# A change to a kernel

A Trainium2 kernel in raw Bass. Each change is traced through the code before it is run; then its result is given, and at the end why.

## The inputs

The reference program's inputs, by name, type and shape:

~~~text
L0_attn_a_u: float32 [16, 256, 128]
L0_attn_a_A_log: float32 [64]
L0_attn_a_D: float32 [128]
L0_attn_a_C_re: float32 [128, 64]
L0_attn_a_C_im: float32 [128, 64]
L0_attn_a_log_dt: float32 [128]
L0_attn_b_W_attn: float32 [768, 128]
L0_attn_b_W_proj: float32 [128, 512]
L0_ffn_Wg: float32 [128, 8]
L0_ffn_bg: float32 [8]
L0_ffn_W1: float32 [8, 128, 256]
L0_ffn_b1: float32 [8, 256]
L0_ffn_W2: float32 [8, 256, 128]
L0_ffn_b2: float32 [8, 128]
~~~

## The kernel

This version passes the check below. Parts that the changes do not touch are left out, as marked.

~~~python
import math
from contextlib import ExitStack
from dataclasses import dataclass
import numpy as np
import concourse.bass as bass
from concourse import mybir
F32 = mybir.dt.float32
F16 = mybir.dt.float16
U32 = mybir.dt.uint32
I32 = mybir.dt.int32
ALU = mybir.AluOpType
ACT = mybir.ActivationFunctionType
AX_X = mybir.AxisListType.X
P = 128
BATCH, SEQ, D = 16, 256, 128
HALVES = SEQ // P
TILES = BATCH * HALVES
STATES = 64
EXPERTS, HIDDEN = 8, 256
HBLK = HIDDEN // P
HEADS, SETS = 16, 4
HD = D // HEADS
EPS = 1e-5
FREQ = 2 * SEQ
BANK = 512
QUARTER = 64
QUARTERS = SEQ // QUARTER
GROUPS = D // 4
# ... lines 29 to 31 left out
CONV_TILES = CONV_BATCHES * HALVES
FFN_TILES = 4
FFN_CHUNKS = TILES // FFN_TILES
CH = FFN_TILES * P
# ... lines 36 to 51 stand in the diff
WSCALE = 64.0
WG_SCALE = 1024.0
W_MIN, W_MAX, B1_MAX = 2.0 ** -3, 2.0 ** 7, 2.0 ** 13
B2_SCALE = 4.0
# ... lines 56 to 60 left out
ROWS = 2 * LANES * HD
def dft_constants():
# ... lines 63 to 67 left out
    cos_last = cos[:P].copy()
# ... lines 69 to 72 left out
    sin_packed = sin.copy()
# ... lines 74 to 78 left out
    def by_sample(m):
        return np.ascontiguousarray(m.T.reshape(HALVES, P, m.shape[0]).transpose(1, 0, 2)).astype(np.float32)
# ... lines 81 to 98 left out
def build_in(nc, dr, out, ctx):
    def sb(name, shape, dt=F32, of=ctx):
        return of.enter_context(nc.sbuf_tensor(name, shape, dt))
    def sem(name):
        return ctx.enter_context(nc.semaphore(name))
    psum = ctx.enter_context(nc.psum_tensor("psum", [P, 8 * BANK], F32))
    def bank(n):
        return psum[:, n * BANK:(n + 1) * BANK]
# ... lines 107 to 115 left out
    normed = sb("normed", [P, TILES, D])
# ... lines 117 to 121 left out
    eye = sb("eye", [P, P])
# ... lines 123 to 128 left out
    w2 = sb("w2_parts", [P, 2, EXPERTS * HBLK, D], F16)
    b2, b2_parts = sb("b2", [EXPERTS, D]), sb("b2_parts", [COMB_ROWS, CH], F16)
    eye_half = sb("eye_half", [P, P], F16)
    wqkv = sb("wqkv", [P, (SETS + 2) * D])
    wqkv_parts = sb("wqkv_parts", [P, 2, SETS + 2, D], F16)
    wproj = sb("wproj", [P, SETS, D])
# ... lines 135 to 142 left out
    with ExitStack() as own:
        w1_whole = sb("w1_whole", [P, EXPERTS, HIDDEN], of=own)
        w2_whole = sb("w2_whole", [P, EXPERTS * HBLK, D], of=own)
        b2_whole = sb("b2_whole", [COMB_ROWS, CH], of=own)
        tap_cols = sb("tap_in", [P, 2 * 2 * GROUPS + QUARTER + 1], of=own)
        skip_d = sb("skip_d", [1, D], of=own)
        folded = sb("folded", [P, 2, 2, BANK], of=own)
# ... lines 150 to 156 left out
        tap_rows = sb("tap_rows", [P, GROUPS // LANES, 2 * QUARTER], of=own)
        ktap = sb("ktap", [P, HALVES, D], of=own)
        khat = sb("khat", [P, 5, D], of=own)
        prod = sb("prod", [P, 2, 4, BANK], of=own)
        yhat = sb("yhat", [P, 2, 4, BANK], of=own)
    with ExitStack() as own:
        at_x = sb("at_x", [P, 2, 2, SEQ], F16, of=own)
# ... lines 164 to 179 stand in the diff
    with ExitStack() as own:
        hidden_whole = sb("hidden_whole", [P, HRING, HBLK, CH], of=own)
        gen_w1 = sb("gen_w1", [P, EXPERTS, HIDDEN], of=own)
        gen_w2 = sb("gen_w2", [P, EXPERTS * HBLK, D], of=own)
    with ExitStack() as own:
        gen_xt = sb("gen_xt", [P, SEQ], of=own)
        gen_qk = sb("gen_qk", [P, SETS + 1, SEQ], of=own)
        gen_v = sb("gen_v", [P, HALVES, D], of=own)
        q_h, k_h = sb("gen_q_head", [HD, SETS, SEQ], of=own), sb("gen_k_head", [HD, SEQ], of=own)
        v_h = sb("gen_v_head", [P, HALVES, HD], of=own)
# ... lines 190 to 195 left out
        o_h = sb("gen_out", [P, SETS * HALVES, HD], of=own)
        gen_tok, gen_rows = sb("gen_out_tokens", [P, SETS * D], of=own), sb("gen_out_rows", [P, SETS * P], of=own)
    BH = BATCH * HEADS
    kept_x = nc.dram_tensor("kept_x", [P, TILES, D], F32, kind="Internal").ap()
    scratch = nc.dram_tensor("qk_parts", [2, ROWS, QUADS, SETS + 2, SEQ], F16, kind="Internal").ap()
    dq = nc.dram_tensor("gen_q", [BH, SETS, HD, SEQ], F32, kind="Internal").ap()
    dk = nc.dram_tensor("gen_k", [BH, HD, SEQ], F32, kind="Internal").ap()
    dv = nc.dram_tensor("gen_v_rows", [BH, SEQ, HD], F32, kind="Internal").ap()
    do = nc.dram_tensor("gen_o", [BH, SETS, SEQ, HD], F32, kind="Internal").ap()
# ... lines 205 to 208 left out
    s_cols, s_small, s_forward, s_taps, s_inverse, s_w1, s_w2, s_expw, s_attw = (sem(n) for n in (
        "landed_tap_cols", "landed_small", "landed_forward", "landed_taps", "landed_inverse", "landed_w1", "landed_w2",
        "landed_expert_rows", "landed_attn_weights"))
    s_x = [sem(f"landed_x{i}") for i in range(CONV_CHUNKS)]
    s_kept, s_stored = sem("kept_x_stored"), sem("out_stored")
# ... lines 214 to 221 left out
    def new_norm(tag):
        return Norm(*(sem(f"{tag}_{n}") for n in ("bn_stats", "bn_aggr", "var_eps", "rstd", "normed")))
    conv_norm, expert_norm, mixed_norm = new_norm("conv"), new_norm("expert"), new_norm("mixed")
    half_ready = sem("minus_half_set")
    dt_ready, z_ready, leaped, weight_zeroed, weight_ready, gridded, gridded_too, powered, tapped = (sem(n) for n in (
        "neg_a_dt", "z_ready", "leaped", "weight_zeroed", "weight_ready", "gridded", "gridded_by_gpsimd", "powered",
        "tapped"))
    ktap_copied, khat_up, khat_copied = sem("ktap_copied"), sem("khat_up"), sem("khat_copied")
    ktap_moved, skip_added = sem("ktap_moved"), sem("skip_added")
    rows_first, rows_second, taps_turned = sem("first_tap_rows"), sem("second_tap_rows"), sem("taps_turned")
    scaled, high_cut, w1_low, w2_low, qkv_low = (sem(n) for n in (
        "weights_scaled", "high_cut", "w1_low_cut", "w2_low_cut", "qkv_low_cut"))
    wg_high, wg_cut, logits_begun = sem("wg_high_cut"), sem("wg_cut"), sem("logits_begun")
    b2_scaled, b2_high, b2_cut = sem("b2_scaled"), sem("b2_high_cut"), sem("b2_cut")
    transformed, multiplied, combined, inverted, conv_out = (sem(n) for n in (
        "transformed", "multiplied", "combined", "inverted", "conv_out"))
    conv_negated, offset_ready, mean_negated, route_offset, conv_normed, fold_first, summed_up, differed = (sem(n) for n in (
        "conv_mean_negated", "offset_ready", "mean_negated", "route_offset", "conv_normed_by_scalar", "first_folded", "fold_sums", "fold_differences"))
    xt_up, xt_copied, xt_high, xt_low, logit_up, routed, gap_exp = (sem(n) for n in (
        "xt_up", "xt_copied", "xt_high", "xt_low", "logits_up", "routed", "gap_exp"))
    combt_up, combt_copied, base_up, based = (sem(n) for n in ("comb_t_up", "comb_t_copied", "base_up", "based"))
    last_down, last_accum = sem("last_expert_down"), sem("last_expert_accumulated")
    hid_up, relued, low_first, low_second, down_up, accum = (sem(n) for n in (
        "hidden_up", "relued", "low_first_half", "low_second_half", "down_up", "accumulated"))
    STEPS = 13
    STACK = 2 * 2 * LANES * 16
    ranged, range_up, counted, count_up, judged = (sem(n) for n in (
        "weight_ranged", "weight_range_up", "counted", "count_up", "judged"))
    zeroed, at_up, at_high, at_low, qkv_up, hi_done, lo_done, v_up, v_copied = (sem(n) for n in (
        "v_zeroed", "at_x_up", "at_x_high", "at_x_low", "qkv_up", "qk_high", "qk_low", "v_up", "v_copied"))
    s_parts = [sem(f"parts_stored{i}") for i in range(2)]
    s_stack = [sem(f"stack_landed{i}") for i in range(2)]
    scored, exped, masked, weighed = (sem(n) for n in (
        "scored", "exped", "masked", "weighed"))
    turned, inverted_den, o_normed, rows_up, in_count, projected, attn_done = (sem(n) for n in (
        "out_turned", "den_inverted", "out_normed", "rows_turned", "range_counted", "projected", "attn_done"))
    g_stream, g_weights = sem("gen_stream_landed"), sem("gen_weights_landed")
    g_pe, g_act, g_dve, g_dma = (sem(n) for n in ("gen_tensor", "gen_scalar", "gen_vector", "gen_dma"))
    l_in, l_p, l_v, l_t, l_a, l_out = (sem(n) for n in (
        "loop_loads", "loop_tensor", "loop_vector", "loop_inverse", "loop_scalar", "loop_stores"))
    IN, PEN, VN, AN, OUTN = 16 * (2 + HALVES), 3, 5, 2, 16 * SETS
# ... lines 263 to 272 left out
    first = Experts(0, False, stream, mixed, hidden_first, hidden_parts_first, w1, w2)
# ... lines 274 to 313 left out
    def gpsimd_conv_offset(e, ch):
        tiles = slice(ch * CONV_TILES, (ch + 1) * CONV_TILES)
        e.tensor_scalar(offset[:, tiles], meanvar[:, tiles, 0], -1.0, None, ALU.mult).then_inc(conv_negated, 1)
        e.wait_ge(conv_norm.rstd, ch + 1)
        e.wait_ge(conv_negated, ch + 1)
        e.tensor_tensor(offset[:, tiles], offset[:, tiles], rstd[:, tiles], ALU.mult).then_inc(offset_ready, 1)
# ... lines 320 to 332 left out
    def vector_fold_first(e):
        wait_to_fold(e, 0)
        fold(e, 0, 0, ALU.add).then_inc(fold_first, 1)
        fold(e, 0, 1, ALU.subtract).then_inc(fold_first, 1)
# ... lines 337 to 339 left out
    def vector_fold(e, ch):
        wait_to_fold(e, ch)
        fold(e, ch, 1, ALU.subtract).then_inc(differed, 1)
    def sync_loads(e):
# ... lines 344 to 348 left out
        e.dma_start(eye[:], dr["c_eye"]).then_inc(s_small, 16)
# ... lines 350 to 366 left out
        e.dma_start(wproj[:], dr["w_proj_rows"]).then_inc(s_attw, 16)
# ... lines 368 to 373 left out
    def scalar_taps(e):
        e.wait_ge(s_cols, 16)
        e.activation(neg_a[:], tap_cols[:, 4 * GROUPS + QUARTER:], ACT.Exp)
        e.activation(dt[:], log_dt, ACT.Exp).then_inc(dt_ready, 1)
# ... lines 378 to 381 left out
        for i, (lo, hi) in enumerate(GRIDS):
            if i + 1 == len(GRIDS):
                e.wait_ge(tapped, 1)
                e.copy(tap_rows[:, 0:LANES, :].rearrange("p g l -> p (g l)"), bank(6)).then_inc(rows_first, 1)
            e.wait_ge(gridded, i + 1)
            piece = powers[:, lo:hi, :].rearrange("p n l -> p (n l)")
            e.activation(piece, piece, ACT.Exp).then_inc(powered, 1)
# ... lines 389 to 393 left out
        for i, (lo, hi) in enumerate(((0, 4), (4, 5))):
            e.wait_ge(khat_up, i + 1)
            e.copy(khat[:, lo:hi, :], bank(7 - i)[:, 0:(hi - lo) * P]).then_inc(khat_copied, 1)
    def ktap_move(s, r):
        turned = psum[QUARTER * s:QUARTER * (s + 1), 4 * BANK:6 * BANK]
# ... lines 399 to 408 left out
    def vector_taps(e):
        e.wait_ge(dt_ready, 1)
        e.tensor_scalar(z[:], dt[:], neg_a[:, 0:1], -1.0, ALU.mult, ALU.mult).then_inc(z_ready, 1)
# ... lines 412 to 415 left out
        for j in range(2):
            rows = slice(j * STATES, (j + 1) * STATES)
# ... lines 418 to 425 left out
        e.tensor_copy(tap_rows[:, LANES:, :].rearrange("p g l -> p (g l)"), bank(7)).then_inc(rows_second, 1)
# ... lines 427 to 436 left out
    def tensor_taps(e):
        e.wait_ge(weight_ready, 1)
        for g in range(GROUPS):
# ... lines 440 to 442 left out
            lane, at = g % LANES, g // LANES * 2 * QUARTER
# ... lines 444 to 449 left out
        for half, landed in enumerate((rows_first, rows_second)):
# ... lines 451 to 468 left out
    def scalar_scale(e, whole, source, landed, count):
        e.wait_ge(landed, count)
        e.mul(whole, source, WSCALE).then_inc(scaled, 1)
    def scalar_cut(e, i, whole):
        e.wait_ge(scaled, i + 1)
        e.copy(CUTS[i][1][0], whole).then_inc(high_cut, 1)
    def scalar_conv(e):
# ... lines 476 to 485 left out
        e.mul(wg_parts[:, 0:EXPERTS], wg[:], WG_SCALE).then_inc(wg_high, 1)
        e.mul(b2_whole[:], b2_whole[:], B2_SCALE).then_inc(b2_scaled, 1)
        e.wait_ge(b2_scaled, 1)
        e.copy(b2_parts[:], b2_whole[:]).then_inc(b2_high, 1)
# ... lines 490 to 492 left out
    def gpsimd_cut_biases(e):
        low = slice(COMB, 2 * COMB)
        e.wait_ge(b2_high, 1)
        e.tensor_tensor(b2_parts[low, :], b2_whole[low, :], b2_parts[low, :], ALU.subtract).then_inc(b2_cut, 1)
    def vector_cut_routing(e):
        e.wait_ge(wg_high, 1)
        e.scalar_tensor_tensor(out=wg_parts[:, EXPERTS:], in0=wg[:], scalar=WG_SCALE, in1=wg_parts[:, 0:EXPERTS],
                               op0=ALU.mult, op1=ALU.subtract).then_inc(wg_cut, 1)
    def gpsimd_low_weights(e, i, n):
        flat, (high, low) = CUTS[i]
        share = flat.shape[1] // CONV_CHUNKS
        cols = slice(n * share, (n + 1) * share)
# ... lines 505 to 532 left out
    def gpsimd_combine(e, ch, f):
# ... lines 534 to 537 left out
        e.tensor_tensor(yhat[:, s, f, :], prod[:, f, 0, :], prod[:, f, 1, :], ALU.subtract).then_inc(combined, 1)
# ... lines 539 to 541 left out
    def tensor_inverse(e, ch):
# ... lines 543 to 545 left out
        for h in range(HALVES):
            if ch:
                e.wait_ge(conv_out, HALVES * (ch - 1) + h + 1)
            if ch in APART:
                blocks = ((0, 0), (1, 1)) if h == 0 else ((2, 2), (3, 3))
            else:
                blocks = ((0, 0), (1, 1), (2 + 2 * h, 2), (3 + 2 * h, 3))
# ... lines 553 to 623 left out
    def gpsimd_xt_low(e, m, ch):
        s = ch % 2
        e.wait_ge(xt_high, m.at + ch + 1)
        e.tensor_tensor(xt_parts[:, s, 1, :], xt[:, s, :], xt_parts[:, s, 0, :], ALU.subtract).then_inc(xt_low, 1)
    def logits_whole(m, ch):
        return m.whole or ch == 1 or (m is first and ch == 0)
    def tensor_logits(e, m, ch):
# ... lines 631 to 639 left out
        for i in range(FFN_TILES):
# ... lines 641 to 644 left out
            else:
                to = bias_bank(m, ch)[:, 2 * i * EXPERTS:2 * (i + 1) * EXPERTS]
# ... lines 647 to 649 left out
    def vector_top(e, m, ch):
# ... lines 651 to 656 left out
        else:
# ... lines 658 to 661 left out
            e.scalar_tensor_tensor(out=logits[:, s], in0=made[:, :, 1], scalar=1.0 / WG_SCALE, in1=logits[:, s],
                                   op0=ALU.mult, op1=ALU.add).then_inc(routed, 1)
# ... lines 664 to 671 left out
        e.tensor_tensor(gap[:, s, :], top[:, s, :, 1], top[:, s, :, 0], ALU.subtract).then_inc(routed, 1)
    def scalar_gap(e, m, ch):
        n, s = m.at + ch, ch % 2
        e.wait_ge(routed, STEPS * n + 4)
        e.activation(gap[:, s, :], gap[:, s, :], ACT.Exp).then_inc(gap_exp, 1)
    def vector_pick(e, m, ch):
        n, s = m.at + ch, ch % 2
        at = STEPS * n
# ... lines 680 to 685 left out
        e.tensor_tensor(wpair[:, s, 1, :], wpair[:, s, 0, :], gap[:, s, :], ALU.mult).then_inc(routed, 1)
# ... lines 687 to 690 left out
    def vector_comb(e, m, ch):
        n, s = m.at + ch, ch % 2
        at = STEPS * n
# ... lines 694 to 700 left out
        if n >= 2:
            e.wait_ge(accum, EXPERTS * (n - 1))
# ... lines 703 to 707 left out
        e.tensor_scalar(comb_y[:, s], comb[:, s], 1.0 if m.whole else 1.0 / WSCALE, None, ALU.mult).then_inc(routed, 1)
        e.wait_ge(routed, at + 11)
        e.tensor_tensor(comb_parts[:, s, 2, :], whole, comb_parts[:, s, 0, :], ALU.subtract).then_inc(routed, 1)
# ... lines 711 to 725 left out
    def scalar_comb_t(e, m, ch):
# ... lines 727 to 730 left out
        if m.whole:
            e.copy(comb_t[:, s, :], bank(6)[0:EXPERTS, :]).then_inc(combt_copied, 1)
        else:
            e.copy(comb_rows[:, s, :], bank(6)[0:COMB_ROWS, 0:P]).then_inc(combt_copied, 1)
# ... lines 735 to 745 left out
    def vector_base(e, m, ch):
# ... lines 747 to 749 left out
        e.scalar_tensor_tensor(out=m.y[:, t0:t0 + FFN_TILES, :], in0=bias_bank(m, ch).rearrange("p (t m) -> p t m", m=D),
                               scalar=1.0 if m.whole else 1.0 / B2_SCALE, in1=m.x[:, t0:t0 + FFN_TILES, :],
                               op0=ALU.mult, op1=ALU.add).then_inc(based, 1)
    def tensor_up(e, m, ch, ex):
# ... lines 754 to 759 left out
        for k in range(HBLK):
# ... lines 761 to 763 left out
            cols = slice(k * P, (k + 1) * P)
            if m.whole:
                e.matmul(bank(u % 4), m.w1[:, ex, cols], xt[:, s, :], start=True, stop=True).then_inc(hid_up, 1)
# ... lines 767 to 771 left out
    def scalar_relu(e, m, ch, ex):
        i = (m.at + ch) * EXPERTS + ex
        r = i % HRING
        scale = 1.0 if m.whole else 1.0 / WSCALE
# ... lines 776 to 785 left out
    def vector_low(e, m, ch, ex):
# ... lines 787 to 789 left out
        e.tensor_tensor(m.hidden_parts[:, r, 1, 0, :], m.hidden[:, r, 0, :], m.hidden_parts[:, r, 0, 0, :],
                        ALU.subtract).then_inc(low_first, 1)
    def gpsimd_low(e, m, ch, ex):
# ... lines 793 to 795 left out
        e.tensor_tensor(m.hidden_parts[:, r, 1, 1, :], m.hidden[:, r, 1, :], m.hidden_parts[:, r, 0, 1, :],
                        ALU.subtract).then_inc(low_second, 1)
# ... lines 798 to 806 left out
    def tensor_down(e, m, ch, ex):
# ... lines 808 to 819 left out
        if i >= 2 and not is_last(m, ch, ex):
            e.wait_ge(accum, i - 1)
# ... lines 822 to 832 left out
    def vector_accumulate(e, m, ch, ex):
# ... lines 834 to 838 left out
        else:
            e.wait_ge(accum, i)
# ... lines 841 to 850 left out
        last.then_inc(accum, 1)
# ... lines 852 to 855 left out
    def vector_mixed_stats(e, ch):
        e.wait_ge(accum, EXPERTS * (ch + 1))
# ... lines 858 to 868 left out
    def vector_range(e, step):
# ... lines 870 to 884 left out
        elif step == EXPERTS + 2:
            e.wait_ge(ranged, EXPERTS + 2)
            e.wait_ge(counted, 3)
            e.tensor_scalar(within[:], extents[:], W_MIN * WSCALE, None, ALU.is_ge).then_inc(ranged, 1)
            e.wait_ge(ranged, EXPERTS + 3)
            e.scalar_tensor_tensor(out=within[:, 4:5], in0=extents[:, 4:5], scalar=W_MAX * WSCALE, in1=within[:, 4:5],
                                   op0=ALU.is_le, op1=ALU.mult)
            e.scalar_tensor_tensor(out=within[:, 0:3], in0=extents[:, 0:3], scalar=W_MAX * WSCALE, in1=within[:, 0:3],
                                   op0=ALU.is_le, op1=ALU.mult)
# ... lines 894 to 898 left out
    def tensor_range(e):
        e.wait_ge(based, 2 * FFN_CHUNKS)
        e.wait_ge(ranged, EXPERTS + 1)
        for n in range(4):
            last = e.transpose(bank(7)[0:1, n * P:(n + 1) * P], extent[:, n:n + 1], eye[:])
        last.then_inc(range_up, 1)
    def at_bank(b):
        return 7 if b == 0 else 6
    def tensor_at_x(e, b):
        e.wait_ge(mixed_norm.out, HALVES * b // FFN_TILES + 1)
        if b == 0:
            e.wait_ge(based, FFN_CHUNKS - 1)
        elif b == 2:
# ... lines 912 to 930 stand in the diff
    def qkv_sets(j):
        return range(2 * j, min(2 * j + 2, SETS + 1))
    def tensor_qk(e, b, j):
# ... lines 934 to 944 left out
        to = bank(qkv_bank(b, j))
        for n, g in enumerate(qkv_sets(j)):
            for i, (w_part, x_part) in enumerate(PRODUCTS):
                last = e.matmul(to[:, n * SEQ:(n + 1) * SEQ], wqkv_parts[:, w_part, g, :], at_x[:, b % 2, x_part, :],
                                start=(i == 0), stop=(i == len(PRODUCTS) - 1))
        last.then_inc(qkv_up, 1)
    def qk_places(b, j, part):
        if j < 2:
            return parts[:, b % 2, part, 2 * j:2 * j + 2, :]
        blocks = parts[:, b % 2].rearrange("p h g t -> p (h g) t")
        at = (KEYS, SETS + 2 + SWAPPED) if part == 0 else (SWAPPED, SETS + 2 + KEYS)
        return blocks[:, at[0]:at[1] + 1:at[1] - at[0], :]
# ... lines 957 to 960 left out
    def scalar_qk_high(e, b, j):
        e.wait_ge(qkv_up, 3 * b + j + 1)
        e.mul(qk_places(b, j, 0), qk_source(b, j), 1.0 / WSCALE).then_inc(hi_done, 1)
    def vector_qk_high(e, b, j):
# ... lines 965 to 967 left out
        e.tensor_scalar(qk_places(b, j, 0), qk_source(b, j), 1.0 / WSCALE, None, ALU.mult).then_inc(hi_done, 1)
    def vector_qk_low(e, b, j):
        e.wait_ge(hi_done, 3 * b + j + 1)
        high = qk_places(b, j, 0) if j < 2 else parts[:, b % 2, 0, KEYS:KEYS + 1, :].to_broadcast([P, 2, SEQ])
        e.scalar_tensor_tensor(out=qk_places(b, j, 1), in0=qk_source(b, j), scalar=1.0 / WSCALE, in1=high, op0=ALU.mult,
                               op1=ALU.subtract).then_inc(lo_done, 1)
    def sync_stack(e, b):
# ... lines 975 to 978 left out
        for c in range(QUADS):
            e.dma_start(scratch[s].rearrange("(p h) c g t -> p h c (g t)", h=2)[:, :, c],
                        parts[c * SLOT:(c + 1) * SLOT, s].rearrange("p h g t -> p h (g t)")).then_inc(s_parts[s], 16)
        e.wait_ge(s_parts[s], 64 * (b // 2 + 1))
        if b >= 2:
            e.wait_ge(scored, STEPS_B * (b - 1))
        for lane in range(LANES):
            rows = scratch[s, 2 * HD * lane:2 * HD * (lane + 1)]
            for twice in range(2):
                at = slice(SLOT * lane + 2 * HD * twice, SLOT * lane + 2 * HD * (twice + 1))
                e.dma_start(qstack[at, s].rearrange("p c g t -> p c (g t)"),
                            rows[:, :, 0:SETS, :].rearrange("p c g t -> p c (g t)")).then_inc(s_stack[s], 16)
                e.dma_start(kstack[at, s], rows[:, :, KEYS + twice, :]).then_inc(s_stack[s], 16)
    def tensor_v(e, b):
        s = b % 2
        if b == 0:
            e.wait_ge(combt_copied, FFN_CHUNKS)
        elif b + 1 < BATCH:
# ... lines 997 to 1020 stand in the diff
        b, c, t = step_of(n)
        s, to = b % 2, psum[:, TILE * (n % 2):TILE * (n % 2 + 1)]
        if n >= 2:
            e.wait_ge(exped, n - 1)
        elif n == 1:
            e.wait_ge(relued, HBLK * EXPERTS * FFN_CHUNKS)
            e.wait_ge(accum, EXPERTS * FFN_CHUNKS - LAG)
        else:
# ... lines 1029 to 1111 stand in the diff
            e.scalar_tensor_tensor(out=in_bounds[:], in0=rd, scalar=RDEN_MAX, in1=in_bounds[:], op0=ALU.is_le,
                                   op1=ALU.mult).then_inc(in_count, 1)
        else:
            e.scalar_tensor_tensor(out=in_bounds[:], in0=rd, scalar=RDEN_MIN, in1=in_bounds[:], op0=ALU.is_ge,
                                   op1=ALU.mult).then_inc(in_count, 1)
    def project_bank(b):
        return bank(6) if b + 1 < BATCH else bank(7)
    def tensor_project(e, b, h):
# ... lines 1120 to 1122 left out
        elif b + 3 == BATCH and h == 0:
            e.wait_ge(v_copied, BATCH - 1)
        elif b + 3 == BATCH:
            e.wait_ge(attn_done, HALVES * b + 1)
        elif b + 2 == BATCH and h == 0:
            e.wait_ge(routed, STEPS * FFN_CHUNKS + 1)
        elif b + 2 == BATCH:
            e.wait_ge(attn_done, HALVES * b + 1)
# ... lines 1131 to 1137 stand in the diff
        tile = HALVES * b + h
        e.wait_ge(projected, tile + 1 if b + 1 < BATCH else HALVES * (b + 1))
        if b == 0:
            e.wait_ge(s_kept, 16 * CONV_CHUNKS)
        e.tensor_tensor(stream[:, tile, :], project_bank(b)[:, h * P:(h + 1) * P], mixed[:, tile, :], ALU.add)\
# ... lines 1143 to 1150 left out
    def tensor_count(e):
        e.wait_ge(combt_copied, 2 * FFN_CHUNKS)
        e.wait_ge(counted, 1)
        e.transpose(bank(6)[0:1, 0:P], good[:, 1:2], eye[:])
        e.wait_ge(ranged, EXPERTS + 1)
        e.transpose(bank(6)[0:1, P:2 * P], extent[:, 4:5], eye[:]).then_inc(count_up, 1)
# ... lines 1157 to 1360 left out
                    elif ex in (2, 3, 4):
                        vector_qk_low(e, 1, ex - 2)
        for due in TAIL:
            vector_accumulate(e, first, *due)
# ... lines 1365 to 1372 stand in the diff
        for ch in range(FFN_CHUNKS):
            for ex in range(EXPERTS):
                gpsimd_low(e, first, ch, ex)
                if ch == 0 and ex in WEIGHTS_BESIDE:
# ... lines 1377 to 1381 left out
                    gpsimd_route(e, first, ch + 1, routing_step(ch + 1, ex))
                if ch in (1, 2) and ex == 3:
                    gpsimd_mixed_rstd(e, ch - 1)
# ... lines 1385 to 1397 stand in the diff
                    tensor_up(e, second, ch, ex)
                if (ch, ex) == (0, 0):
                    e.wait_ge(attn_done, HALVES * (BATCH - 1))
# ... lines 1401 to 1419 left out
    def scalar_second(e):
        e.wait_ge(scored, LAST)
# ... lines 1422 to 1428 left out
    def vector_second(e):
        for ch in range(FFN_CHUNKS):
            for ex in range(EXPERTS):
                vector_low(e, second, ch, ex)
                if (ch, ex) == (0, 0):
                    vector_turn(e, LAST // 4 - 1)
# ... lines 1435 to 1473 left out
    def sync_store_last(e):
        for t in range(0, FFN_TILES, FFN_TILES // 2):
            if t == 0:
                e.wait_ge(last_accum, FFN_TILES // 2)
            else:
                e.wait_ge(accum, 2 * EXPERTS * FFN_CHUNKS)
            at = slice(TILES - FFN_TILES + t, TILES - FFN_TILES // 2 + t)
            e.dma_start(out_tiles[:, at, :], mixed[:, at, :]).then_inc(s_stored, 16)
    def sync_store(e, m, ch, stored_of):
        t0 = ch * FFN_TILES
        e.wait_ge(accum, EXPERTS * (m.at + ch + 1))
        e.dma_start(out_tiles[:, t0:t0 + FFN_TILES, :], mixed[:, t0:t0 + FFN_TILES, :]).then_inc(stored_of, 16)
    LAST = BATCH * STEPS_B
    STARTS = [divmod(n, STEPS_B) for n in range(LAST)]
    def tensor_beside(e, b, at):
# ... lines 1489 to 1496 left out
        if b + 1 == BATCH:
            if at == 0:
                e.wait_ge(v_copied, BATCH)
# ... lines 1500 to 1503 left out
                tensor_project(e, b - 1, at // 10)
    def tensor_attention(e):
        for n in range(LAST):
# ... lines 1507 to 1516 stand in the diff
                e.wait_ge(down_up, EXPERTS * FFN_CHUNKS)
            scalar_exp(e, n)
            if n == LAST - STEPS_B:
                scalar_xt(e, second, 0)
            elif n == LAST - STEPS_B + 6:
# ... lines 1522 to 1533 left out
        if b and at in (6 if b + 1 < BATCH else 9, 10):
# ... lines 1535 to 1558 left out
    def vector_attention(e):
        for n in range(LAST):
# ... lines 1561 to 1563 left out
    def gpsimd_attention(e):
        for n in range(LAST):
            b, at = STARTS[n]
            if at == 3 and b % 2 == 0 and b // 2 + 2 < FFN_CHUNKS:
                gpsimd_mixed_rstd(e, b // 2 + 2)
            if at == 3 and b % 2 and b >= 3:
                gpsimd_route_rstd(e, second, (b - 3) // 2)
            if n == LAST - STEPS_B + 1:
                gpsimd_xt_low(e, second, 0)
            gpsimd_mask(e, n)
    MAIN = 2 * FFN_CHUNKS * EXPERTS
    GEN = 3 * FFN_CHUNKS * EXPERTS
    WROTE = 16 * (SETS + 1 + HALVES)
    def tensor_general_experts(e, m, weights_landed):
        e.wait_ge(g_weights, weights_landed)
        for ch in range(FFN_CHUNKS):
            tensor_xt(e, m, ch)
# ... lines 1581 to 1593 left out
    def vector_general_experts(e, m):
        for ch in range(FFN_CHUNKS):
# ... lines 1596 to 1602 left out
            if m is gen_first:
                e.wait_ge(accum, EXPERTS * (m.at + ch + 1))
# ... lines 1605 to 1611 left out
    def sync_general(e):
# ... lines 1613 to 1615 left out
        e.wait_ge(accum, GEN)
        e.wait_ge(mixed_norm.out, 2 * FFN_CHUNKS)
        e.dma_start(gen_masked[:], dr["c_masked"]).then_inc(g_dma, 16)
        for b in range(BATCH):
            heads = slice(b * HEADS, (b + 1) * HEADS)
            e.wait_ge(g_act, 2 * (b + 1))
            for g in range(SETS):
                e.dma_start(dq[heads, g], gen_qk[:, g, :]).then_inc(g_dma, 16)
            e.dma_start(dk[heads], gen_qk[:, SETS, :]).then_inc(g_dma, 16)
            for h in range(HALVES):
                e.dma_start(dv[heads, h * P:(h + 1) * P, :].rearrange("n t d -> t n d"),
                            gen_v[:, h, :].rearrange("t (n d) -> t n d", d=HD)).then_inc(g_dma, 16)
# ... lines 1628 to 1641 left out
        for t in range(TILES):
# ... lines 1643 to 1645 left out
            for n in range(HEADS):
                e.dma_start(
                    gen_tok[:].rearrange("p (g l c d) -> p g l c d", g=SETS, l=LANES, d=HD)[:, :, n % LANES, n // LANES, :],
                    do[b * HEADS + n, :, h * P:(h + 1) * P, :].rearrange("g t d -> t g d")).then_inc(g_dma, 16)
# ... lines 1650 to 1655 left out
    def tensor_general(e):
        tensor_general_experts(e, gen_first, 32)
        e.wait_ge(accum, GEN)
# ... lines 1659 to 1697 left out
        for t in range(TILES):
            e.wait_ge(g_dma, 16 + WROTE * BATCH + 16 * HEADS * (t + 1))
# ... lines 1700 to 1709 left out
    def scalar_general(e):
        scalar_general_experts(e, gen_first)
        e.wait_ge(accum, GEN)
        for b in range(BATCH):
            e.wait_ge(g_pe, 2 * b + 1)
            e.copy(gen_xt[:], psum[:, 0:SEQ]).then_inc(g_act, 1)
# ... lines 1716 to 1724 left out
        with e.Fori(0, BH) as i:
# ... lines 1726 to 1731 left out
            e.copy(turned_w[:].rearrange("p g n -> p (g n)"), psum[:, SETS * BANK:2 * SETS * BANK]).then_inc(l_a, 1)
        for t in range(TILES):
            e.wait_ge(g_pe, 2 * BATCH + 2 * t + 1)
            e.copy(gen_rows[:], psum[:, 0:SETS * P]).then_inc(g_act, 1)
        e.wait_ge(g_dve, TILES)
        scalar_general_experts(e, gen_second)
    def vector_general(e):
# ... lines 1739 to 1741 left out
        with e.Fori(0, BH) as i:
# ... lines 1743 to 1750 left out
            e.tensor_scalar(shift[:], peak[:], -SCALE, None, ALU.mult).then_inc(l_v, 1)
# ... lines 1752 to 1754 left out
            e.tensor_tensor(weights[:], weights[:], inv_total[:].rearrange("p (n a) -> p n a", a=1).to_broadcast(
                [P, SETS * HALVES, SEQ]), ALU.mult).then_inc(l_v, 1)
            e.wait_ge(l_p, i * PEN + 3)
            e.tensor_copy(o_h[:], psum[:, 0:SETS * HALVES * HD].rearrange("p (n d) -> p n d", d=HD)).then_inc(l_v, 1)
        for t in range(TILES):
            e.wait_ge(g_pe, 2 * BATCH + 2 * t + 2)
            e.tensor_tensor(stream[:, t, :], psum[:, BANK:BANK + D], mixed[:, t, :], ALU.add).then_inc(g_dve, 1)
# ... lines 1762 to 1769 left out
    def unless_good(e, body, found):
        e.wait_ge(accum, MAIN)
# ... lines 1772 to 1824 left out
def kernel(**inputs):
# ... lines 1826 to 1845 left out
    blocks = np.zeros((3, FFN_TILES, EXPERTS, FFN_TILES, D), np.float32)
# ... lines 1847 to 1858 left out
~~~

## The check

Each version is built for the chip and then run in the instruction-level simulator with its race detector on. The run must end, and the outputs must be finite and agree with the reference within bounds. A version can fail by a data race, a semaphore race, a deadlock, NaN or inf, wrong values, a read of memory that it has not written, or a refusal by the build. The simulator fills memory that was never written with NaN and refuses most reads of bytes that still belong to an earlier tile.

## Change 1, to the kernel above

~~~diff
--- before.py
+++ after.py
@@ -36,16 +36,19 @@
 QUADS, LANES = 4, 4
 SLOT = 32
 SCALE = 1.0 / math.sqrt(HD)
-PAIRS = SETS // 2
 TILE = 3 * BANK
-BOTH = None
-STEPS_Q = (((0, 0, 0), (1, 0, 0), (2, 1, BOTH)),
-           ((2, 0, 0), (3, 0, 0), (0, 1, BOTH)),
-           ((1, 1, BOTH), (3, 1, BOTH), (0, 0, 1)),
-           ((1, 0, 1), (2, 0, 1), (3, 0, 1)))
-SUMS_Q = ((0, 0, 1), (1, 0, 2), (1, 1, 2), (0, 1, 3))
+EARLY, LATE, ACROSS = range(3)
+BLK = P // 2
+STEPS_Q = (((EARLY, 0, 0), (EARLY, 1, BANK), (LATE, 2, 2 * BANK)),
+           ((EARLY, 2, 0), (EARLY, 3, BANK), (LATE, 0, 2 * BANK)),
+           ((ACROSS, 0, 0), (ACROSS, 2, BANK), (LATE, 1, 2 * BANK), (LATE, 3, 2 * BANK + SETS * BLK)),
+           ((ACROSS, 1, 0), (ACROSS, 3, BANK)))
+COLS_Q = (2 * BANK + SETS * BLK, 2 * BANK + SETS * BLK, 3 * BANK, 2 * BANK)
+SUMS_Q = (EARLY, ACROSS, LATE)
 STEPS_B = 4 * QUADS
-PROBS = 7
+SUMS_B = len(SUMS_Q) * QUADS
+MASKS_Q = 3
+PROBS = 8
 KEYS, SWAPPED = SETS, SETS + 1
 RDEN_MIN, RDEN_MAX = 1e-15, 1e25
 MASKED = -1e38
@@ -164,16 +167,16 @@
         parts = sb("parts", [P, 2, 2, SETS + 2, SEQ], F16, of=own)
         qstack = sb("qstack", [P, 2, QUADS, SETS, SEQ], F16, of=own)
         kstack = sb("kstack", [P, 2, QUADS, SEQ], F16, of=own)
-        vstack = sb("vstack", [P, 2, HALVES, 2 * HD + HEADS * SLOT], of=own)
+        vstack = sb("vstack", [P, 2, 3, HEADS, HALVES, 2 * HD], of=own)
         with ExitStack() as inner:
             sb("prob_first_steps", [P, 2, TILE], of=inner)
             hidden_first = sb("hidden_first", [P, HRING, HBLK, CH], of=inner)
             hidden_parts_first = sb("hidden_parts_first", [P, HRING, 2, HBLK, CH], F16, of=inner)
         prob = sb("prob", [P, PROBS, TILE], of=own)
         o_tok = sb("o_tok", [P, 2, BANK], of=own)
-        o_norm = sb("o_norm", [P, PAIRS, 2 * 2 * LANES, SLOT], of=own)
+        o_norm = sb("o_norm", [P, HALVES, 2 * 2 * LANES, SLOT], of=own)
         rden = sb("rden", [P, 2, QUADS, 2 * 2 * LANES, 2], of=own)
-        o_rows = sb("o_rows", [P, PAIRS, HALVES, 2, P], of=own)
+        o_rows = sb("o_rows", [P, HALVES, SETS, P], of=own)
     with ExitStack() as own:
         hidden_second = sb("hidden_second", [P, HRING, HBLK, CH], of=own)
         hidden_parts_second = sb("hidden_parts_second", [P, HRING, 2, HBLK, CH], F16, of=own)
@@ -912,19 +915,21 @@
             e.wait_ge(accum, EXPERTS * FFN_CHUNKS - 1)
         else:
             e.wait_ge(v_copied, max(1, b - 1))
-        for h in range(HALVES):
-            last = e.transpose(bank(at_bank(b))[:, h * P:(h + 1) * P], normed[:, HALVES * b + h, :], eye[:])
+        for at, h in ((0, 1), (P, 1), (P + BLK, 0)):
+            last = e.transpose(bank(at_bank(b))[:, at:at + P], normed[:, HALVES * b + h, :], eye[:])
         last.then_inc(at_up, 1)
+    def at_source(b):
+        return bank(at_bank(b))[:, BLK:BLK + SEQ]
     def scalar_at_x_high(e, b):
         e.wait_ge(at_up, b + 1)
-        e.copy(at_x[:, b % 2, 0, :], bank(at_bank(b))[:, 0:SEQ]).then_inc(at_high, 1)
+        e.copy(at_x[:, b % 2, 0, :], at_source(b)).then_inc(at_high, 1)
     def vector_at_x_high(e, b):
         e.wait_ge(at_up, b + 1)
         e.wait_ge(v_up, b - 1)
-        e.tensor_copy(at_x[:, b % 2, 0, :], bank(at_bank(b))[:, 0:SEQ]).then_inc(at_high, 1)
+        e.tensor_copy(at_x[:, b % 2, 0, :], at_source(b)).then_inc(at_high, 1)
     def vector_at_x_low(e, b):
         e.wait_ge(at_high, b + 1)
-        e.tensor_tensor(at_x[:, b % 2, 1, :], bank(at_bank(b))[:, 0:SEQ], at_x[:, b % 2, 0, :], ALU.subtract)\
+        e.tensor_tensor(at_x[:, b % 2, 1, :], at_source(b), at_x[:, b % 2, 0, :], ALU.subtract)\
          .then_inc(at_low, 1)
     def qkv_bank(b, j):
         return (6, 7, 6)[j] if b == 0 else 6
@@ -997,24 +1002,35 @@
             e.wait_ge(lo_done, 3 * (b + 2))
         else:
             e.wait_ge(attn_done, HALVES * (BATCH - 2))
-        for h in range(HALVES):
+        places = [(slice(0, P), P, ACROSS)]
+        places += [(slice(BLK * half, BLK * (half + 1)), P * half + BLK * kind, kind) for kind in (EARLY, LATE)
+                   for half in range(HALVES)]
+        for rows, first_token, kind in places:
             for i, (w_part, x_part) in enumerate(PRODUCTS):
-                last = e.matmul(bank(6)[:, h * P:(h + 1) * P], at_x[:, s, x_part, h * P:(h + 1) * P],
+                last = e.matmul(bank(6)[rows, kind * P:(kind + 1) * P],
+                                at_x[:, s, x_part, first_token:first_token + rows.stop - rows.start],
                                 wqkv_parts[:, w_part, SETS + 1, :], start=(i == 0), stop=(i == len(PRODUCTS) - 1))
         last.then_inc(v_up, 1)
-    def v_places(b):
-        return vstack[:, b % 2, :, 2 * HD:].rearrange("p h (n r) -> p h n r", r=SLOT)[:, :, :, 0:HD]
-    def v_source():
-        return bank(6)[:, 0:HALVES * D].rearrange("p (h n d) -> p h n d", n=HEADS, d=HD)
+    def v_moves(b):
+        source = bank(6)[:, 0:3 * D].rearrange("p (k n d) -> p k n d", n=HEADS, d=HD)
+        places = vstack[:, b % 2, :, :, :, 0:HD]
+        for half in range(HALVES):
+            rows = slice(BLK * half, BLK * (half + 1))
+            yield places[rows, 0:2, :, half], source[rows, 0:2]
+        yield places[:, ACROSS, :, 0], source[:, ACROSS]
     def scalar_v_first(e):
         e.wait_ge(v_up, 1)
-        e.wait_ge(zeroed, 3)
-        e.mul(v_places(0), v_source(), 1.0 / WSCALE).then_inc(v_copied, 1)
+        e.wait_ge(zeroed, 4)
+        for place, source in v_moves(0):
+            last = e.mul(place, source, 1.0 / WSCALE)
+        last.then_inc(v_copied, 1)
     def vector_v(e, b):
         e.wait_ge(v_up, b + 1)
         if b >= 2:
-            e.wait_ge(weighed, STEPS_B * (b - 1))
-        e.tensor_scalar(v_places(b), v_source(), 1.0 / WSCALE, None, ALU.mult).then_inc(v_copied, 1)
+            e.wait_ge(weighed, SUMS_B * (b - 1))
+        for place, source in v_moves(b):
+            last = e.tensor_scalar(place, source, 1.0 / WSCALE, None, ALU.mult)
+        last.then_inc(v_copied, 1)
     def step_of(n):
         return n // STEPS_B, n // 4 % QUADS, n % 4
     def tensor_scores(e, n):
@@ -1029,83 +1045,96 @@
             e.wait_ge(relued, HBLK * EXPERTS * FFN_CHUNKS - 1)
         if n % STEPS_B == 0:
             e.wait_ge(s_stack[s], STACK * (b // 2 + 1))
-        for i, (lane, keys, pair) in enumerate(STEPS_Q[t]):
+        for kind, lane, col in STEPS_Q[t]:
             at = slice(SLOT * lane, SLOT * (lane + 1))
-            if keys == 0:
-                queries = qstack[at, s, c, 2 * pair:2 * pair + 2, :].rearrange("p g (h q) -> p h g q", q=P)
-            else:
-                queries = qstack[at, s, c, :, P:SEQ]
-            last = e.matmul(to[:, i * BANK:(i + 1) * BANK], kstack[at, s, c, keys * P:(keys + 1) * P], queries, start=True,
-                            stop=True)
+            queries = qstack[at, s, c].rearrange("p g (h l q) -> p h l g q", h=HALVES, q=BLK)
+            if kind == ACROSS:
+                last = e.matmul(to[:, col:col + BANK], kstack[at, s, c, P:2 * P], queries[:, 0], start=True, stop=True)
+                continue
+            for half in range(HALVES):
+                rows = slice(BLK * half, BLK * (half + 1))
+                key = P * half + BLK * kind
+                if kind == EARLY:
+                    moving, place = queries[:, half], to[rows, col:col + BANK]
+                else:
+                    moving, place = queries[:, half, 1], to[rows, col:col + SETS * BLK]
+                last = e.matmul(place, kstack[at, s, c, key:key + BLK], moving, start=True, stop=True)
         last.then_inc(scored, 1)
     def scalar_exp(e, n):
         if n >= PROBS:
-            q, t = divmod(n - PROBS, 4)
-            e.wait_ge(weighed, 4 * q + (3 if t < 2 else 4))
+            e.wait_ge(weighed, len(SUMS_Q) * ((n - PROBS) // 4 + 1))
         e.wait_ge(scored, n + 1)
-        e.activation(prob[:, n % PROBS, :], psum[:, TILE * (n % 2):TILE * (n % 2 + 1)], ACT.Exp, scale=SCALE)\
+        cols = COLS_Q[n % 4]
+        e.activation(prob[:, n % PROBS, 0:cols], psum[:, TILE * (n % 2):TILE * (n % 2) + cols], ACT.Exp, scale=SCALE)\
          .then_inc(exped, 1)
-    def gpsimd_masked(e, kept, second_keys):
-        sign = -1 if second_keys else 1
-        return e.affine_select(kept, kept, [[0, kept.shape[1]], [0, 2], [sign, P]], ALU.is_ge, 0.0, base=0,
-                               channel_multiplier=-sign)
+    def gpsimd_masked(e, kept, half):
+        sign = 1 if half else -1
+        return e.affine_select(kept, kept, [[0, n] for n in kept.shape[1:-1]] + [[sign, BLK]], ALU.is_ge, 0.0,
+                               base=BLK * half, channel_multiplier=-sign)
     def gpsimd_mask(e, n):
         t = n % 4
-        blocks = prob[:, n % PROBS, :].rearrange("p (n g q) -> p n g q", g=2, q=P)
+        if t == MASKS_Q:
+            return
         e.wait_ge(exped, n + 1)
         if t < 2:
-            gpsimd_masked(e, blocks[:, 0:3:2], False)
-            gpsimd_masked(e, blocks[:, 4:6], True).then_inc(masked, 1)
-        elif t == 2:
-            gpsimd_masked(e, blocks[:, 0:4], True)
-            gpsimd_masked(e, blocks[:, 4:5], False).then_inc(masked, 1)
+            kept = prob[:, n % PROBS, :].rearrange("p (n l g q) -> p n l g q", n=3, l=2, q=BLK)[:, :, 0]
         else:
-            gpsimd_masked(e, blocks[:, 0:5:2], False).then_inc(masked, 1)
-    def weights_of(n, lane, keys, pair):
-        t, i = next((t, i) for t, banks in enumerate(STEPS_Q) for i, held in enumerate(banks)
-                    if held[:2] == (lane, keys) and held[2] in (pair, BOTH))
-        ring = prob[:, (n + t) % PROBS, i * BANK:(i + 1) * BANK]
-        return ring if keys == 0 else ring[:, pair * SEQ:(pair + 1) * SEQ]
-    def tensor_weigh(e, n):
-        b, c, t = step_of(n)
-        keys, pair, needs = SUMS_Q[t]
-        if n % STEPS_B == 0:
-            e.wait_ge(v_copied, b + 1)
-        if n == 0:
-            e.wait_ge(accum, EXPERTS * FFN_CHUNKS)
-        elif t == 0:
-            e.wait_ge(turned, n // 4)
-        e.wait_ge(masked, n - t + needs + 1)
-        to = bank(7) if keys == 0 else bank(7)[:, SEQ:2 * SEQ]
+            kept = prob[:, n % PROBS, 2 * BANK:3 * BANK].rearrange("p (g q) -> p g q", q=BLK)
+        for half in range(HALVES):
+            last = gpsimd_masked(e, kept, half)
+        last.then_inc(masked, 1)
+    def weights_of(q, kind, lane):
+        t, col = next((t, at) for t, held in enumerate(STEPS_Q) for of, head, at in held if (of, head) == (kind, lane))
+        return prob[:, (4 * q + t) % PROBS, col:col + (SETS * BLK if kind == LATE else BANK)]
+    def tensor_weigh(e, q, kind, last_of_quad):
+        b, c = divmod(q, QUADS)
+        if kind == EARLY:
+            if c == 0:
+                e.wait_ge(v_copied, b + 1)
+            if q == 0:
+                e.wait_ge(accum, EXPERTS * FFN_CHUNKS)
+            else:
+                e.wait_ge(turned, q)
+            e.wait_ge(masked, MASKS_Q * q + 2)
+        elif kind == ACROSS:
+            e.wait_ge(exped, 4 * (q + 1))
+        else:
+            e.wait_ge(masked, MASKS_Q * (q + 1))
+        to = bank(7)[:, SETS * BLK:BANK] if kind == LATE else bank(7)
         for lane in range(LANES):
-            first = SLOT * (c * LANES + lane) + 2 * HD * (1 - pair)
-            last = e.matmul(to[SLOT * lane:SLOT * (lane + 1)], vstack[:, b % 2, keys, first:first + SLOT],
-                            weights_of(n - t, lane, keys, pair), start=(t == 0), stop=(t == 3))
+            last = e.matmul(to[SLOT * lane:SLOT * (lane + 1)],
+                            vstack[:, b % 2, kind, c * LANES + lane].rearrange("p h r -> p (h r)"),
+                            weights_of(q, kind, lane), start=(kind == EARLY), stop=last_of_quad)
         last.then_inc(weighed, 1)
     def vector_turn(e, t):
         b, c, _ = step_of(4 * t)
         r = t % 2
-        e.wait_ge(weighed, 4 * (t + 1))
-        e.transpose(o_tok[:, r, :], bank(7)).then_inc(turned, 1)
-        heads = o_tok[:, r, :].rearrange("p (n i r) -> p n i r", i=PAIRS, r=2 * HD)
+        e.wait_ge(weighed, len(SUMS_Q) * (t + 1))
+        by_token = bank(7).rearrange("p (l g t) -> p g l t", l=2, t=BLK)
+        e.transpose(o_tok[:, r, :].rearrange("p (g l t) -> p g l t", l=2, t=BLK), by_token).then_inc(turned, 1)
+        heads = o_tok[:, r, :].rearrange("p (n i r) -> p n i r", i=HALVES, r=2 * HD)
         e.wait_ge(turned, t + 1)
         e.reciprocal(rden[:, b % 2, c], heads[:, :, :, HD]).then_inc(inverted_den, 1)
         e.wait_ge(inverted_den, t + 1)
         e.tensor_tensor(o_norm[:, :, :, HD * c:HD * (c + 1)].rearrange("p i n d -> p n i d"),
                         heads[:, :, :, 0:HD],
                         rden[:, b % 2, c].rearrange("p n (i a) -> p n i a", a=1).to_broadcast(
-                            [P, 2 * 2 * LANES, PAIRS, HD]),
+                            [P, 2 * 2 * LANES, HALVES, HD]),
                         ALU.mult).then_inc(o_normed, 1)
     def vector_rows(e, b):
         e.wait_ge(o_normed, QUADS * (b + 1))
         if b:
             e.wait_ge(projected, HALVES * b)
-        e.transpose(o_rows[:].rearrange("p a h k t -> p (a h k t)"), o_norm[:].rearrange("p a n r -> p (a n r)"))\
+        blocks = o_norm[:, 0].rearrange("p (g l n) r -> p g l (n r)", g=SETS, l=2)
+        rows = o_rows[:, 0].rearrange("p g (l t) -> p g l t", l=2)
+        for late in range(2):
+            e.transpose(rows[:, :, 1 - late], blocks[:, :, late])
+        e.transpose(o_rows[:, 1].rearrange("p g t -> p (g t)"), o_norm[:, 1].rearrange("p n r -> p (n r)"))\
          .then_inc(rows_up, 1)
     def vector_bounds(e, b, upper):
         rd = rden[:, b % 2].rearrange("p g n i -> p (g n i)")
         if b == 0 and not upper:
-            e.wait_ge(zeroed, 3)
+            e.wait_ge(zeroed, 4)
         else:
             e.wait_ge(in_count, 2 * b + upper)
         if upper:
@@ -1131,7 +1160,7 @@
         else:
             e.wait_ge(turned, BATCH * QUADS)
         for g in range(SETS):
-            last = e.matmul(project_bank(b)[:, h * P:(h + 1) * P], o_rows[:, g // 2, h, g % 2, :], wproj[:, g, :],
+            last = e.matmul(project_bank(b)[:, h * P:(h + 1) * P], o_rows[:, 1 - h, g, :], wproj[:, g, :],
                             start=(g == 0), stop=(g == SETS - 1))
         last.then_inc(projected, 1)
     def vector_attended(e, b, h):
@@ -1365,8 +1394,10 @@
     def gpsimd_clear(e):
         e.memset(vstack[:], 0.0).then_inc(zeroed, 1)
         e.wait_ge(zeroed, 1)
-        ones = vstack[:, :, :, 2 * HD:].rearrange("p s h (n r) -> p s h n r", r=SLOT)
-        e.memset(ones[:, :, :, :, HD:HD + 1], 1.0).then_inc(zeroed, 1)
+        e.memset(vstack[:, :, ACROSS, :, 0, HD:HD + 1], 1.0)
+        for half in range(HALVES):
+            e.memset(vstack[BLK * half:BLK * (half + 1), :, 0:2, :, half, HD:HD + 1], 1.0).then_inc(zeroed, 1)
+            e.wait_ge(zeroed, 2 + half)
         e.memset(in_bounds[:], 1.0).then_inc(zeroed, 1)
     WEIGHTS_BESIDE = {0: (0, 2), 1: (1, 1), 2: (0, 3), 3: (1, 2), 4: (1, 3)}
     def gpsimd_first(e):
@@ -1385,13 +1416,12 @@
                 if ch == 1 and ex >= EXPERTS - CONV_CHUNKS:
                     gpsimd_low_weights(e, 2, ex - (EXPERTS - CONV_CHUNKS))
     def tensor_second(e):
-        tensor_weigh(e, LAST - 4)
-        tensor_weigh(e, LAST - 3)
+        tensor_weigh(e, LAST // 4 - 1, EARLY, False)
+        tensor_weigh(e, LAST // 4 - 1, LATE, False)
         e.wait_ge(exped, LAST)
         tensor_up(e, second, 0, 0)
-        tensor_weigh(e, LAST - 2)
+        tensor_weigh(e, LAST // 4 - 1, ACROSS, True)
         tensor_up(e, second, 0, 1)
-        tensor_weigh(e, LAST - 1)
         for ch in range(FFN_CHUNKS):
             for ex in range(EXPERTS):
                 if ch or ex >= 2:
@@ -1507,10 +1537,9 @@
             if n > 2:
                 tensor_scores(e, n)
             tensor_beside(e, *STARTS[n])
-            if n >= 4:
-                at = n - n % 4 - 4
-                for i in ((), (0,), (1, 2), (3,))[n % 4]:
-                    tensor_weigh(e, at + i)
+            if n >= 4 and n % 4:
+                kind = SUMS_Q[n % 4 - 1]
+                tensor_weigh(e, n // 4 - 1, kind, kind == SUMS_Q[-1])
     def scalar_attention(e):
         for n in range(LAST):
             if n == 2:
~~~

### Trace

1. Hunks in order.
- Constants: `STEPS_Q`, `COLS_Q`, `SUMS_Q`, `SUMS_B` = 12, `MASKS_Q` = 3, `PROBS` 7 to 8.
- Buffers: `vstack`, `prob`, `o_rows` change shape.
- `tensor_at_x`: three transposes per batch, read at column 64 through `at_source`.
- `tensor_v` and `v_moves`: five V groups in bank 6, three copies.
- `tensor_scores`, `scalar_exp`, `gpsimd_mask`: 64-row blocks in banks 0 to 5, and a new mask.
- `tensor_weigh`: three sums per quad in bank 7, on `weighed`.
- `vector_turn`, `vector_rows`, `tensor_project`: permuted transposes.
- `gpsimd_clear`: `zeroed` ends at 4.
- `tensor_second` and `tensor_attention`: new order of sums.

2. Token order. The transposes put half 1 at columns 0 and 128, and half 0 at 192, overwriting 192..255. Columns 64..319 then hold row blocks B3, B2, B0, B1, where B2 and B3 are stored rows 128..191 and 192..255. Is key block B3 right for both queries of half 0? The old mask on second keys kept `p >= q`, so the second half is stored reversed and B3 is its earlier block. EARLY with B3 and B0, LATE with B2 and B1 on l = 1, and ACROSS with keys 128..255 on half 0 queries then cover the causal set.

3. Scores. A step's tile is 1536 columns. For t = 0, EARLY fills 0..511 and 512..1023 on both 64-row halves, and LATE fills 1024..1279; `COLS_Q[0]` is 1280. Step 2 fills all 1536 and step 3 fills 1024. `scalar_exp` therefore reads no unwritten PSUM. Operands are K = 32 and M = 64 at partition 0 or 64, with N = 512 or 256, inside one bank.

4. Row tiles. Step 2 holds `(LATE, 1, 2 * BANK), (LATE, 3, 2 * BANK + SETS * BLK)`. Lane 1 uses partitions 32..63 as its row tile and lane 3 uses 96..127. Both write partitions 0..63 and 64..127 of the same bank back to back, without a wait. The old steps gave each lane its own bank. The Trainium skill's PSUM page says different row tiles must not access one bank at the same time, and that software must synchronise them. This is a bank conflict on the chip; whether the simulator's detector models it is not shown.

5. Semaphore counts. At n = 5, 6, 7 the sums EARLY, ACROSS and LATE of quad 0 run; they wait for `masked` 2, `exped` 4 and `masked` 3. `scalar_exp` at n = 8 waits for `weighed` 3, which the TensorE queue reaches at n = 7, before `tensor_scores(8)`. At n = 100 the slot is 4, last used by n = 92, quad 23, and the wait is 72 = 3·24. For the last quad, 63, `tensor_second` runs EARLY, LATE, ACROSS and `weighed` reaches 192, as `vector_turn(63)` expects. No cycle appears here. `vector_v` waits for 12·(b−1), which is all of batch b−2.

6. Sums. EARLY covers all 512 columns of bank 7 with `start`, so LATE on 256..511 and ACROSS on 0..511 accumulate onto written columns. Lanes are separate quadrants with K = 128, so no row tile differs. LATE's `(g q)` columns match bank columns l = 1, and `weights_of` returns 256 for LATE.

7. V. Rows for half 0 sit on partitions 0..63 and go to `half` 0; the other slots stay zero from the memset, so the 32 output rows separate the halves. ACROSS occupies half 0 with tokens 128..255. The three copies write disjoint places, and the increment is on the last. This place holds.

8. Turn and rows. `by_token` reorders (l g t) to (g l t), and `heads` splits 32 rows as 2 by 16, with the denominator at 8. `rows[:, :, 1 - late]` swaps B3 and B2 back, and `o_rows[:, 1 - h, g, :]` picks stored half h. The shapes agree: 4 by 64 on both sides.

9. Clear. The four increments are whole memset, half 0 ones, half 1 ones, `in_bounds`. Both consumers wait for 4. The ACROSS ones carry no increment but precede the others on the same queue. The whole memset is followed by `e.wait_ge(zeroed, 1)` before the same bytes are written again: a same-engine overwrite on GpSimd is guarded by a wait.

10. Mask. `for half in range(HALVES): last = gpsimd_masked(e, kept, half)` passes the same `kept`, all 128 partitions, twice. The first condition is p − q ≥ 0 and keeps every p ≥ 64; the second is 64 − p + q ≥ 0 and keeps every p < 64. Values are right if the second sees the first's result. Is that ordered? Each call is in place: the second reads and writes precisely the first's output. Only `last.then_inc(masked, 1)` follows, and no wait stands between. The old version issued two selects on disjoint blocks, such as `blocks[:, 0:3:2]` and `blocks[:, 4:6]`.

11. Does same-engine order close it? `gpsimd_conv_offset` writes `offset`, increments `conv_negated`, and waits for it before reading `offset` with the next GpSimd instruction, on the same partitions. The GpSimd page says consecutive Pool instructions are no barrier between cores, although one core serves the same 16 partitions in its own order, so on the chip the stale read is unlikely here. The detector, however, needs an edge for dependent accesses on GpSimd, as the guarded pairs in the printed code suggest. The pair occurs at n = 0, 1, 2 and in every later quad.

12. Space. `prob` grows by 6144 bytes and `vstack` by 3840 per partition; `o_norm` and `o_rows` keep their size. The total cannot be formed from the printed lines.

13. Weighing. Layout, counts and values hold. Two accesses are left unordered: the double in-place `affine_select` on `prob`, met first at n = 0, and the two LATE lanes sharing a bank at n = 2. The first is on every schedule. Both belong to the same class. The forecast is a data race reported on `prob`; some chance of passing remains if the detector accepts in-order GpSimd accesses on the same partitions.

Verdict before the run: it fails with a data race (chance of passing: 38 in 100).

### Result

The version failed with a data race.

~~~text
RaceCondition: Single-core race (core 0)
READ(prob) without proper synchronization with prior op WRITE(prob) which is Pool instruction #155, but this READ is only synchronized with Pool instructions through #152.
Prior Instruction I-1549 :  PL TensorScalarAffineSelect wait:S[exped]>=1 out=[dt.float32@prob_set:[[12288, 128], [512, 3], [1, 256]]] in=[R[Pool_zero], dt.float32@prob_set:[[12288, 128], [512, 3], [1, 256]]] base=0 pattern=[[0, 3], [0, 4], [-1, 64]] channel_multiplier=1 compare_op=AluOpType.is_ge fill_value=nan 
Current Instruction I-1550 :  PL TensorScalarAffineSelect out=[dt.float32@prob_set:[[12288, 128], [512, 3], [1, 256]]] in=[R[Pool_zero], dt.float32@prob_set:[[12288, 128], [512, 3], [1, 256]]] base=64 pattern=[[0, 3], [0, 4], [1, 64]] channel_multiplier=-1 compare_op=AluOpType.is_ge fill_value=nan  update:S[masked]++1
~~~

## Trying a fix

Step 10 found this fault. I-1549 is Pool write #155 with `base=0`; I-1550, with `base=64`, reads the same `prob` bytes, ordered only through #152. A completion wait between the selects is needed; it leaves both full-partition predicates and the counts of `masked` unchanged.

~~~diff
--- before.py
+++ after.py
@@ -255,6 +255,6 @@
     s_parts = [sem(f"parts_stored{i}") for i in range(2)]
     s_stack = [sem(f"stack_landed{i}") for i in range(2)]
-    scored, exped, masked, weighed = (sem(n) for n in (
-        "scored", "exped", "masked", "weighed"))
+    scored, exped, half_masked, masked, weighed = (sem(n) for n in (
+        "scored", "exped", "half_masked", "masked", "weighed"))
     turned, inverted_den, o_normed, rows_up, in_count, projected, attn_done = (sem(n) for n in (
         "out_turned", "den_inverted", "out_normed", "rows_turned", "range_counted", "projected", "attn_done"))
@@ -1081,7 +1081,7 @@
         else:
             kept = prob[:, n % PROBS, 2 * BANK:3 * BANK].rearrange("p (g q) -> p g q", q=BLK)
-        for half in range(HALVES):
-            last = gpsimd_masked(e, kept, half)
-        last.then_inc(masked, 1)
+        gpsimd_masked(e, kept, 0).then_inc(half_masked, 1)
+        e.wait_ge(half_masked, MASKS_Q * (n // 4) + t + 1)
+        gpsimd_masked(e, kept, 1).then_inc(masked, 1)
     def weights_of(q, kind, lane):
         t, col = next((t, at) for t, held in enumerate(STEPS_Q) for of, head, at in held if (of, head) == (kind, lane))
~~~

Each first select raises `half_masked` once, so its wait counts 3·(n // 4) + t + 1, at most 192, and orders the second select after the write. The increment precedes the wait on one queue, so no cycle arises. One more semaphore is used, and the total cannot be formed from the printed lines. The larger risk is a later fault that the stop at the first mask hid, such as the two LATE lanes in one bank. Chance of passing: 82 in 100.

The patched version failed with a data race.

~~~text
PsumBankConflict: PSUM bank conflict (core 0): PE WRITE(psum) and the earlier PE WRITE(psum) both use PSUM bank 2, partitions 0-31, and nothing orders them: the earlier instruction is PE instruction #2176 and engine PE is only synchronized with PE instructions through #2119. PSUM collision: two Tensor Engine matmuls from different row tiles (stationary operands at SBUF partitions 32 and 96, tiling mode 32x64) write the same PSUM bank quadrant (partitions 0-63 and 0-63) without ordering. The PE array runs different row tiles of one tiling mode concurrently; on trn2 this is NRT error 1004 (PSUM_COLLISION) at 4 or more fp32 columns per matmul and silently wrong sums at 1-2 columns. Order the two with a semaphore wait, or put them on different banks. (neuron-cc's scheduler fences such pairs, in a pass concourse does not run; Tile serializes the accesses to each PSUM bank.)
[cut]
~~~

### A second try, on top of the first

The first fault is gone: the run reports no race on `prob`, and a fault that it hid now shows, the one that step 4 named. The message, which is cut, puts both PE writes in bank 2, with stationary operands at partitions 32 and 96. These are lanes 1 and 3 times `SLOT`. At n = 2 the tile starts at bank 0, and `(LATE, 1, 2 * BANK), (LATE, 3, 2 * BANK + SETS * BLK)` share its third bank. The earlier write is PE #2176, but synchronisation reaches only #2119. That line of `STEPS_Q` set it off. Lane 3 needs a wait on lane 1's completion. Moving lane 3 to step 3 would also serve, but changes `COLS_Q` and the masks. The other steps give each lane its own bank.

~~~diff
--- before.py
+++ after.py
@@ -255,6 +255,6 @@
     s_parts = [sem(f"parts_stored{i}") for i in range(2)]
     s_stack = [sem(f"stack_landed{i}") for i in range(2)]
-    scored, exped, half_masked, masked, weighed = (sem(n) for n in (
-        "scored", "exped", "half_masked", "masked", "weighed"))
+    scored, late_scored, exped, half_masked, masked, weighed = (sem(n) for n in (
+        "scored", "late_scored", "exped", "half_masked", "masked", "weighed"))
     turned, inverted_den, o_normed, rows_up, in_count, projected, attn_done = (sem(n) for n in (
         "out_turned", "den_inverted", "out_normed", "rows_turned", "range_counted", "projected", "attn_done"))
@@ -1047,4 +1047,6 @@
             e.wait_ge(s_stack[s], STACK * (b // 2 + 1))
         for kind, lane, col in STEPS_Q[t]:
+            if col % BANK:
+                e.wait_ge(late_scored, n // 4 + 1)
             at = slice(SLOT * lane, SLOT * (lane + 1))
             queries = qstack[at, s, c].rearrange("p g (h l q) -> p h l g q", h=HALVES, q=BLK)
@@ -1060,4 +1062,6 @@
                     moving, place = queries[:, half, 1], to[rows, col:col + SETS * BLK]
                 last = e.matmul(place, kstack[at, s, c, key:key + BLK], moving, start=True, stop=True)
+            if t == 2 and lane == 1:
+                last.then_inc(late_scored, 1)
         last.then_inc(scored, 1)
     def scalar_exp(e, n):
~~~

Only the second LATE entry of step 2 has a column that is no multiple of `BANK`, so exactly one wait per quad stands before lane 3. Lane 1's second matmul raises `late_scored` to n // 4 + 1 just before it, in the same queue, so the wait can always be met. `scored` still rides on the last matmul alone. A second new semaphore is used, and wrong values or a later fault could still show, since neither run reached the end. Chance of passing: 82 in 100.

The patched version passed the check.

The run confirms that the waits on `half_masked` and `late_scored` satisfy the check and that outputs agree; the patched version was not run on a chip. It orders both reported pairs and keeps the change's layout. The wait on `late_scored` removes a collision that a chip would meet; the wait on `half_masked` answers the check, and on a chip one core probably kept that order already. The first try called a completion wait between the selects needed, which is too strong: the first select changes only partitions 0 to 63 and the second only 64 to 127, so selects limited to those rows, with the second's `base` adjusted, would touch disjoint bytes. That form was not run. It gives up the overlap of the two selects between Q7 cores, and of lane 1's LATE matmuls with lane 3's. No other printed place needs mending. No run tested the `late_scored` hunks without the `half_masked` ones.

## Why change 1 failed

Two rules decide. The first report asks that a Pool read be synchronized with an earlier Pool write of the same bytes, queue order notwithstanding. The old kernel's selects took disjoint blocks and needed no order between them. The second rule is that of the Trainium skill's PSUM page: different row tiles may not access one bank at the same time, and software must order them. Before the change, each of a step's three entries had a bank to itself.

On a chip, both selects start at partition 0, so one core serves the same partitions in both, and the Trainium skill's GPSIMD page describes stale reads of what a different core wrote. The shared bank is the graver fault there: on trn2 it raises a collision error at this width. Neither was run on a chip.

The trace in hindsight. Steps 10 and 11 decided the first result. That the detector demands an edge was inferred from guarded pairs such as `conv_negated`; the message settled it.

Step 3 has one false phrase: "Operands are K = 32 and M = 64". ACROSS takes `kstack[at, s, c, P:2 * P]`, so M = 128 there.

Step 4's second fault was real. It doubted whether the detector models the shared bank; the run after the first try showed that it does. The first message could not show it, since the run stopped at the mask.

Step 5's counts hold in the patched version. Step 12 left the space total open because of left-out lines; the version built, so it fits.

To carry over. When one GpSimd instruction reads bytes that an earlier one wrote, as two in-place selects over the same view do, check that the second waits for an increment that shows the first complete, that an explicit drain stands between them, or that the two views can be made disjoint; this check does not accept queue order as synchronization for such a pair. When matmuls of different row tiles of one tiling mode write one quadrant of one PSUM bank, check that such a wait or an explicit drain orders them, or give them different banks.
